# A change to a kernel

A Trainium2 kernel in raw Bass. Each change is traced through the code before it is run; then its result is given, and at the end why.

## The inputs

From the reference program:

~~~python
kernel_name = 'mk_flamingo_gated_d1_seqx_r2_279a30'
~~~

The reference program's inputs, by name, type and shape:

~~~text
x: float32 [8, 512, 512]
ctx_1024: float32 [8, 512, 512]
mask_SxS2_bk1: bool [512, 512]
g_xattn: float32 [1]
g_ffn: float32 [1]
L0_xattn_q_w: float32 [512, 512]
L0_xattn_q_b: float32 [512]
L0_xattn_k_w: float32 [512, 512]
L0_xattn_k_b: float32 [512]
L0_xattn_v_w: float32 [512, 512]
L0_xattn_v_b: float32 [512]
L0_xattn_o_w: float32 [512, 512]
L0_xattn_o_b: float32 [512]
L0_ffn_W_r: float32 [512, 512]
L0_ffn_W_k: float32 [512, 512]
L0_ffn_W_v: float32 [512, 512]
L0_ffn_mu_r: float32 [512]
L0_ffn_mu_k: float32 [512]
~~~

## The kernel

This version passes the check below. Parts that the changes do not touch are left out, as marked.

~~~python
from contextlib import ExitStack
import concourse.bass as bass
from concourse import mybir
F32 = mybir.dt.float32
F32R = mybir.dt.float32r
BF16 = mybir.dt.bfloat16
U8 = mybir.dt.uint8
I32 = mybir.dt.int32
ALU = mybir.AluOpType
ACT = mybir.ActivationFunctionType
P = 128
B, S, D = 8, 512, 512
NH, HD = 16, 32
CH = D // P
TT = S // P
GH = P // HD
GROUPS = NH // GH
TILES = GH * TT
EPS = 1e-5
SCALE = 1.0 / float(HD) ** 0.5
MASKED = 2.0 ** 100
RSQRT_MAGIC = float(0x5F3759DF)
NEWTON = 3
PARTS = 3
END = TILES + 1
def parts(kind, n, *steps):
    return {step: [(kind, n, part)] for part, step in enumerate(steps)}
T_STEPS = (7, 8, 9, 10, 11, 12, 13, 16)
PE_SIDE = [
    parts("Q", 1, 0, 1, 2) | parts("K", 1, 3, 5, 7) | parts("V", 2, 10, 13, 16),
    parts("Q", 2, 0, 1, 2) | parts("K", 2, 3, 5, 7) | parts("V", 3, 10, 13, 16),
    parts("Q", 3, 0, 1, 2) | parts("K", 3, 3, 4, 6) | {step: [("T", n, 0)] for n, step in enumerate(T_STEPS)},
    parts("Q", 4, 0, 1, 2) | parts("K", 4, 3, 4, 6) | parts("V", 0, 8, 9, 10) | parts("V", 1, 12, 14, 16),
]
def out_side(lag, r_step):
    table = [{} for _ in range(GROUPS)]
    for c in range(GROUPS):
        for step, items in PE_SIDE[c].items():
            kind, n, part = items[0]
            if kind == "T" or part == PARTS - 1:
                table[c].setdefault(min(step + 1 + (lag if kind != "V" else 0), END), []).append((kind, n))
        table[c][r_step] = [("R", (c - 1) % GROUPS)] + table[c].get(r_step, [])
    return table
HI_STEP, LO_STEP = 1, 2
HI_SIDE, LO_SIDE = out_side(0, HI_STEP), out_side(1, LO_STEP)
EARLY = LO_STEP + 1
PROLOGUE = [("T", n) for n in (4, 5, 6, 7)] + [("K", 0)] + [("T", n) for n in range(4)] + [("Q", 0), ("V", 0), ("V", 1)]
NEXT_BATCH = [("T", n) for n in range(8)] + [("Q", 4), ("K", 4), ("V", 0), ("V", 1)]
ORDER = [item for c in range(GROUPS) for item in
         [i[:2] for step in range(END) for i in PE_SIDE[c].get(step, []) if i[2] == 0] + [("R", c)]]
ORDER_LAST = [item for item in ORDER if item not in NEXT_BATCH]
SIDE_BANKS = 3
SIDE_PER_BATCH = len(ORDER)
HI_PER_BATCH, HI_PROLOGUE = (len([i for i in items if i[0] != "V"]) for items in (ORDER, PROLOGUE))
assert SIDE_PER_BATCH % SIDE_BANKS == 0
SM_RING, P_RING, S_BANKS = 4, 4, 2
HEAD = 1
DMA_HEAD = 16
STACK_DMAS = 6
UNIT = 256
UM = UNIT // P
def build(nc, x, ctx_in, mask, g_xattn, g_ffn, wq, bq, wk, bk, wv, bv, wo, bo, wr, wkk, wvv, mur, muk, ident_d, out, ctx_dram):
    keep = ExitStack()
    stage1 = ExitStack()
    stage2 = ExitStack()
    def sem(name):
        return keep.enter_context(nc.semaphore(name))
    def sb(stack, name, shape, dt=F32):
        return stack.enter_context(nc.sbuf_tensor(name, shape, dt))
    with keep:
        banks = [keep.enter_context(nc.psum_tensor(f"bank{i}", [P, 512], F32)) for i in range(8)]
        ident = sb(keep, "ident", [P, P])
        gates = sb(keep, "gates", [P, 2])
        tg = sb(keep, "tg", [P, 2])
        bq_col = sb(keep, "bq_col", [P, CH])
        bq_neg = sb(keep, "bq_neg", [P, CH])
        bk_col = sb(keep, "bk_col", [P, CH])
        mur_col = sb(keep, "mur_col", [P, CH])
        muk_col = sb(keep, "muk_col", [P, CH])
        bv_row = sb(keep, "bv_row", [P, D])
# ... lines 81 to 84 left out
        act_lo = [sb(stage1, f"{n}T_lo", [P, CH, S], F32R) for n in ("x", "c")]
        nat = [sb(stage1, f"{n}_nat", [P, TT, D]) for n in ("x", "c")]
        qk_hi = [sb(stage1, f"{n}_hi", [P, S], F32R) for n in "qk"]
        qk_lo = [sb(stage1, f"{n}_lo", [P, S], F32R) for n in "qk"]
        stack = [[sb(stage1, f"{n}_stack{s}", [3 * HD, GH, S], F32R) for n in "qk"] for s in range(2)]
        v_sb = sb(stage1, "v_sb", [P, TT, D])
        pT = sb(stage1, "pT", [P, GH, TT, S])
        neg_s = sb(stage1, "neg_s", [P, SM_RING, S])
        probs = sb(stage1, "probs", [P, P_RING, S])
        mask_big = sb(stage1, "mask_big", [P, TT, S], BF16)
        negmax = sb(stage1, "negmax", [P, TILES])
        den = sb(stage1, "den", [P, 2, TILES])
        rden = sb(stage1, "rden", [P, TILES])
        rden_rep = sb(stage1, "rden_rep", [P, TT, GH, HD])
        ctx_sb = sb(stage1, "ctx_sb", [P, 2, S])
        stats = sb(stage1, "stats", [P, TT, 6])
        mv = sb(stage1, "mv", [P, TT, 2])
        var_eps = sb(stage1, "var_eps", [P, TT])
# ... lines 103 to 141 left out
        w_hi_done, w_lo_done = sem("w_hi_done"), sem("w_lo_done")
        x_ld, c_ld = sem("x_ld"), sem("c_ld")
        bn_done, mv_done, pool_chain, xhat_done = sem("bn_done"), sem("mv_done"), sem("pool_chain"), sem("xhat_done")
        side_mm, side_hi, side_done = sem("side_mm"), sem("side_hi"), sem("side_done")
        stacked = [sem(f"stacked_head{j}") for j in range(GH)]
        s_mm, s_min, p_exp, p_tr = sem("s_mm"), sem("s_min"), sem("p_exp"), sem("p_tr")
        pt_out = [sem("pt_out_dve"), sem("pt_out_act")]
# ... lines 149 to 163 left out
        out_st = [sem("out_st0"), sem("out_st1")]
        def side_no(b, item):
            if b is None:
                return PROLOGUE.index(item)
            order = ORDER_LAST if isinstance(b, int) and b == B - 1 else ORDER
            return b * SIDE_PER_BATCH + len(PROLOGUE) + order.index(item)
        def side_bank_of(b, item):
            if b is None:
                return side_bank[PROLOGUE.index(item) % SIDE_BANKS]
            order = ORDER_LAST if isinstance(b, int) and b == B - 1 else ORDER
            return side_bank[(len(PROLOGUE) + order.index(item)) % SIDE_BANKS]
        def hi_no(b, item):
            if b is None:
                return PROLOGUE.index(item)
            order = [i for i in (ORDER_LAST if isinstance(b, int) and b == B - 1 else ORDER) if i[0] != "V"]
            return b * HI_PER_BATCH + HI_PROLOGUE + order.index(item)
        def done(number):
            return number + 1 + SIDE_BANKS
        def listed(table, b, c, step):
            return [i for i in table[c].get(step, []) if not (is_last(b) and i[:2] in NEXT_BATCH)
                    and not (c == 0 and i[:2] == ("R", GROUPS - 1))]
        def previous_r(b, c):
            return done(side_no(b, ("R", c - 1))) if c else b * SIDE_PER_BATCH + len(PROLOGUE) + SIDE_BANKS
        def is_last(b):
            return isinstance(b, int) and b == B - 1
        def tile_no(b, c, i):
            return b * (GROUPS * TILES) + (c * TILES + i)
        def where(c, i):
            c, i = c + i // TILES, i % TILES
            return c % 2, i // TT, i % TT
        def blocks(bank):
            return bank[:].rearrange("p (a t) -> p a t", a=TT)
        def apart(engine):
            engine.sem_inc(unused, 1)
        CHAIN = 3 + 4 * NEWTON
        block = keep.enter_context(nc.Block())
        @block.sync
        def _(sp):
            def load_rows(which, rows, b):
                sp.dma_start(nat[which][:], rows[bass.ds(b * S, S), :].rearrange("(t p) c -> p t c", p=P)).then_inc(
                    (x_ld, c_ld)[which], 16)
            def load_w(n, w):
                sp.dma_start(pT[:, n, :, :], w.rearrange("(a p) e -> p a e", p=P)).then_inc(w_ld[n], 16)
            sp.dma_start(ident[:], ident_d).then_inc(ident_ld, 16)
            load_rows(1, ctx_in, 0)
            load_rows(0, x, 0)
            load_w(1, wk)
            for t, a in ((bq_col, bq), (bk_col, bk)):
                sp.dma_start(t[:], a).then_inc(bias_ld, 16)
            load_w(0, wq)
            load_w(2, wv)
            sp.dma_start(mask_u8, mask.rearrange("(t p) k -> p t k", p=P)).then_inc(mask_ld, 16)
            sp.dma_start(bv_row[:], bv.to_broadcast([P, D])).then_inc(bv_ld, 16)
            for t, a in ((mur_col, mur), (muk_col, muk)):
                sp.dma_start(t[:], a).then_inc(small_ld, 16)
            sp.dma_start(gates[:, 0:1], g_xattn.to_broadcast([P, 1])).then_inc(small_ld, 16)
            sp.dma_start(gates[:, 1:2], g_ffn.to_broadcast([P, 1])).then_inc(small_ld, 16)
            sp.dma_start(tgbo[:], bo.to_broadcast([P, D])).then_inc(small_ld, 16)
            def stack_rows(b, kind, n, bands, source, heads=range(GH)):
                dst = stack[n % 2]["QK".index(kind)]
                for j in heads:
                    for band in bands:
                        sp.dma_start(dst[HD * band:HD * (band + 1), j, :].bitcast(F32),
                                     source[HD * j:HD * (j + 1), :].bitcast(F32)).then_inc(stacked[j], 16)
            def stack_group(b, kind, n):
                if kind == "Q":
                    sp.wait_ge(side_hi, hi_no(b, (kind, n)) + 1)
                    apart(sp)
                    stack_rows(b, kind, n, (0, 1), qk_hi[0])
                sp.wait_ge(side_done, done(side_no(b, (kind, n))))
                apart(sp)
                if kind == "Q":
                    stack_rows(b, kind, n, (2,), qk_lo[0])
                else:
                    for j in range(GH):
                        stack_rows(b, kind, n, (0, 2), qk_hi[1], (j,))
                        stack_rows(b, kind, n, (1,), qk_lo[1], (j,))
            stack_group(None, "K", 0)
            stack_group(None, "Q", 0)
            def batch(b):
                for c in range(GROUPS):
                    for step in range(END + 1):
                        for kind, n in listed(LO_SIDE, b, c, step) + [("R", c)] * (c == GROUPS - 1 and step == END):
                            if kind == "Q":
                                sp.wait_ge(s_mm, tile_no(b, c, 0) + HEAD)
                                apart(sp)
                            if kind in "QK":
                                stack_group(b, kind, n)
                            if kind == "R":
                                sp.wait_ge(side_done, done(side_no(b, (kind, n))))
                                apart(sp)
                                sp.dma_start(ctx_dram[bass.ds(b * D + n * P, P), :], ctx_sb[:, n % 2, :]).then_inc(
                                    ctx_st[n % 2], 16)
                    if c == 0 and not is_last(b):
                        sp.wait_ge(side_mm, b * SIDE_PER_BATCH + len(PROLOGUE))
                        apart(sp)
                        load_rows(0, x, b + 1)
                        load_rows(1, ctx_in, b + 1)
                    if c == 2 and is_last(b):
                        sp.wait_ge(side_mm, side_no(b, ("K", 3)) + 1)
                        apart(sp)
                        for n, w in enumerate((wo, wkk, wr, wvv)):
                            if n >= 2:
                                sp.wait_ge(w2_lo_done, n - 1)
                            sp.dma_start(w2_raw[:, n % 2], w.rearrange("(a p) e -> p a e", p=P)).then_inc(w2_ld[n % 2], 16)
            with sp.Fori(0, B - 1) as b:
                batch(b)
            batch(B - 1)
            for s in range(2):
                sp.wait_ge(ctx_st[s], 16 * 2 * B + DMA_HEAD)
            def load_unit(b, h):
                sp.dma_start(c_raw[:, h], ctx_dram[bass.ds(b * D, D), :].rearrange("(a p) t -> p a t", p=P)[
                    :, :, h * UNIT:(h + 1) * UNIT]).then_inc(c2_ld[h], 16)
                sp.dma_start(x_in[:, h], x[bass.ds(b * S + h * UNIT, UNIT), :].rearrange(
                    "(m p) c -> p m c", p=P)).then_inc(x2_ld[h], 16)
            load_unit(0, 0)
            load_unit(0, 1)
            def step2(b, h):
                if not is_last(b):
                    sp.wait_ge(c2_lo, b * 2 + h + 1)
                    apart(sp)
                    sp.wait_ge(x1_done, (b * 2 + h + 1) * UM)
                    apart(sp)
                    load_unit(b + 1, h)
                sp.wait_ge(o_done, b * 2 + h + 1 + HEAD)
                apart(sp)
                sp.dma_start(out[bass.ds(b * S + h * UNIT, UNIT), :].rearrange("(m p) c -> p m c", p=P),
                             o_sb[:, h]).then_inc(out_st[h], 16)
# ... lines 292 to 299 left out
        def _(pe):
            def one_term(part, dst, w_hi, w_lo, r_hi, r_lo, lhs, rhs):
                left, right = ((w_hi, r_lo), (w_lo, r_hi), (w_hi, r_hi))[part]
                for a in range(CH):
                    mm = nc.tensor.matmul(dst, lhs(left, a), rhs(right, a), start=(part == 0 and a == 0),
                                          stop=(part == PARTS - 1 and a == CH - 1))
                return mm
            def three_terms(*operands):
                for part in range(PARTS):
                    mm = one_term(part, *operands)
                return mm
            def side(b, kind, n, part):
                item = (kind, n)
                bank = side_bank_of(b, item)
                if part == 0:
                    pe.wait_ge(side_done, side_no(b, item) + 1)
                if kind == "T":
                    of = 0 if b is None else b + 1
                    if n < TT:
                        pe.wait_ge(xhat_done, of * TT + n + 1)
                    else:
                        pe.wait_ge(c_ld, of * 16 + 16)
                    rows = nat[n // TT][:, n % TT, :]
                    for a in range(CH):
                        mm = nc.tensor.transpose(bank[:, a * P:(a + 1) * P], rows[:, a * P:(a + 1) * P], ident[:])
                if kind in "QK":
                    which = "QK".index(kind)
                    if n in (0, 4) and part == 0:
                        pe.wait_ge(side_done, done(side_no(b, ("T", TT * which + TT - 1))))
                    cols = slice((n % 4) * P, (n % 4 + 1) * P)
                    mm = one_term(part, bank[:], w1_hi[which], w1_lo[which], act_hi[which], act_lo[which],
                                  lambda w, a: w[:, a, cols], lambda r, a: r[:, a, :])
                if kind == "V":
                    share = 2 * PARTS * CH // PARTS
                    for at in range(part * share, (part + 1) * share):
                        k, term, a = at // (PARTS * CH), at // CH % PARTS, at % CH
                        keys = 2 * (n % 2) + k
                        left, right = ((act_hi[1], w1_lo[2]), (act_lo[1], w1_hi[2]), (act_hi[1], w1_hi[2]))[term]
                        mm = nc.tensor.matmul(bank[:, k * UNIT:(k + 1) * UNIT], left[:, a, keys * P:(keys + 1) * P],
                                              right[:, a, n // 2 * UNIT:(n // 2 + 1) * UNIT],
                                              start=(term == 0 and a == 0), stop=(term == PARTS - 1 and a == CH - 1))
                if kind == "R":
                    pe.wait_ge(rden_ready, b * GROUPS + n + 1 + HEAD)
# ... lines 343 to 347 left out
            def scores(b, c, i):
                slot, j, q = where(c, i)
                if i % TT == 0:
                    pe.wait_ge(stacked[j], (b * GROUPS + c + i // TILES + 1) * STACK_DMAS * 16)
                pe.wait_ge(s_min, tile_no(b, c, i) + 1)
                nc.tensor.matmul(s_bank[i % S_BANKS][:], stack[slot][0][:, j, q * P:(q + 1) * P],
                                 stack[slot][1][:, j, :], start=True, stop=True).then_inc(s_mm, 1)
            def transpose_probs(b, c, i):
                pe.wait_ge(p_exp, tile_no(b, c, i) + 1 + SM_RING)
                pe.wait_ge(pt_out[i % 2], b * (GROUPS * TILES // 2) + (c * TILES + i) // 2 + HEAD)
                for a in range(TT):
                    mm = nc.tensor.transpose(pt_bank[i % 2][:, a * P:(a + 1) * P],
                                             probs[:, i % P_RING, a * P:(a + 1) * P], ident[:])
                mm.then_inc(p_tr, 1)
            def context(b, c):
                for s in range(2):
                    pe.wait_ge(pt_out[s], (b * GROUPS + c + 1) * (TILES // 2) + HEAD)
                pe.wait_ge(side_done, previous_r(b, c))
                for a in range(TT):
                    for j in range(GH):
                        head = c * GH + j
                        nc.tensor.matmul(pv_bank[j * HD:(j + 1) * HD, :], v_sb[:, a, head * HD:(head + 1) * HD],
                                         pT[:, j, a, :], start=(a == 0), stop=(a == TT - 1))
            pe.wait_ge(ident_ld, 16)
            for kind, n in PROLOGUE:
                if kind != "T":
                    pe.wait_ge(w_lo_done, 1 + "KQV".index(kind))
                for part in range(1 if kind == "T" else PARTS):
                    side(None, kind, n, part)
            for i in range(2):
                scores(0, 0, i)
            def batch(b):
                for c in range(GROUPS):
                    for i in range(TILES):
                        if not (is_last(b) and c == GROUPS - 1 and i + 2 >= TILES):
                            scores(b, c, i + 2)
                        for kind, n, part in listed(PE_SIDE, b, c, i):
                            side(b, kind, n, part)
                        transpose_probs(b, c, i)
                    for kind, n, part in listed(PE_SIDE, b, c, TILES):
                        side(b, kind, n, part)
                    context(b, c)
                    side(b, "R", c, 0)
# ... lines 391 to 393 left out
            def o_proj(b, h):
                u = b * 2 + h
                pe.wait_ge(c2_lo, u + 1)
                pe.wait_ge(x1_done, u * UM)
                for m in range(UM):
                    three_terms(o_bank[m][:], c_hi, c_lo, w2_hi[0], w2_lo[0],
                                lambda w, a: w[:, a, m * P:(m + 1) * P], lambda r, a: r[:, a, :]).then_inc(o_mm, 1)
            def transposes(b, h):
                u = b * 2 + h
                pe.wait_ge(kact_done, u * UM + HEAD)
                for m in range(UM):
                    pe.wait_ge(xh_done, u * UM + m + 1)
                    for a in range(CH):
                        mm = nc.tensor.transpose(k_bank[m][:, a * P:(a + 1) * P], xh[:, m, a * P:(a + 1) * P], ident[:])
                    mm.then_inc(t_mm, 1)
            def k_proj(b, h):
                pe.wait_ge(mixlo_done[0], b * 2 + h + 1)
                for m in range(UM):
                    for half in range(2):
                        n = 2 * m + half
                        mm = three_terms(k_bank[m][:, half * UNIT:(half + 1) * UNIT], w2_hi[1], w2_lo[1],
                                         mix_hi[0], mix_lo[0], lambda w, a: w[:, a, n * P:(n + 1) * P],
                                         lambda r, a: r[:, a, :])
                    mm.then_inc(k_mm, 1)
            def r_proj(b, h):
                u = b * 2 + h
                pe.wait_ge(mixlo_done[1], u + 1)
                pe.wait_ge(recept_done, u * UM + HEAD)
                for m in range(UM):
                    three_terms(r_bank[m][:], mix_hi[1], mix_lo[1], w2_hi[2], w2_lo[2],
                                lambda w, a: w[:, a, m * P:(m + 1) * P], lambda r, a: r[:, a, :]).then_inc(r_mm, 1)
            def v_proj(b, h):
                u = b * 2 + h
                pe.wait_ge(kactlo_done, u + 1 + HEAD)
                pe.wait_ge(y_done, u * UM + HEAD)
                for m in range(UM):
                    three_terms(v_bank[m][:], kact_hi, kact_lo, w2_hi[3], w2_lo[3],
                                lambda w, a: w[:, a, m * P:(m + 1) * P], lambda r, a: r[:, a, :]).then_inc(v_mm, 1)
# ... lines 432 to 435 left out
            def step2(b, h):
                k_proj(b, h)
                r_proj(b, h)
                if h == 0:
                    transposes(b, 1)
                elif not is_last(b):
                    transposes(b + 1, 0)
                v_proj(b, h)
                if not is_last(b):
                    o_proj(b + 1, h)
            with pe.Fori(0, B - 1) as b:
# ... lines 447 to 451 left out
        def _(act):
            def split_w(n):
                act.wait_ge(w_ld[n], 16)
                nc.scalar.mul(w1_hi[n][:], pT[:, n], -SCALE if n == 0 else 1.0).then_inc(w_hi_done, 1)
            def side(b, kind, n):
                item = (kind, n)
                bank = side_bank_of(b, item)
                if kind == "V":
                    return
                if kind == "Q" and n:
                    for copied in stacked:
                        act.wait_ge(copied, (b * GROUPS + n) * STACK_DMAS * 16)
                if kind == "R":
                    act.wait_ge(ctx_st[n % 2], (b * 2 + n // 2) * 16 + DMA_HEAD)
                act.wait_ge(side_mm, side_no(b, item) + 1)
                if kind == "T":
                    t = n % TT
                    nc.scalar.copy(act_hi[n // TT][:, :, t * P:(t + 1) * P], blocks(bank)).then_inc(side_hi, 1)
                if kind in "QK":
                    which = "QK".index(kind)
                    bias = (bq_neg, bk_col)[which][:, n % 4:n % 4 + 1]
                    nc.scalar.activation(qk_hi[which][:], bank[:], ACT.Identity, bias=bias).then_inc(side_hi, 1)
                if kind == "R":
                    nc.scalar.copy(ctx_sb[:, n % 2, :], bank[:]).then_inc(side_hi, 1)
            def exp(b, c, i):
                if i == TILES:
                    act.wait_ge(rden_ready, b * GROUPS + c + HEAD)
                act.wait_ge(s_min, tile_no(b, c, i) + 1 + S_BANKS)
                act.wait_ge(p_tr, tile_no(b, c, i) + 1)
                g = (c + i // TILES) % 2
                k = i % TILES
                nc.scalar.activation(probs[:, i % P_RING, :], neg_s[:, i % SM_RING, :], ACT.Exp,
                                     bias=negmax[:, k:k + 1], scale=-1.0,
                                     accum_out=den[:, g, k:k + 1]).then_inc(p_exp, 1)
            def probs_out(b, c, i):
                _, j, q = where(c, i)
                act.wait_ge(p_tr, tile_no(b, c, i) + 1 + P_RING)
                nc.scalar.copy(pT[:, j, :, q * P:(q + 1) * P], blocks(pt_bank[i % 2])).then_inc(pt_out[1], 1)
            for kind, n in PROLOGUE:
# ... lines 491 to 496 left out
                if kind == "Q":
                    act.wait_ge(consts, 1)
                side(None, kind, n)
                if kind == "Q":
                    act.wait_ge(small_ld, 16 * 5)
                    nc.scalar.activation(tg[:], gates[:], ACT.Tanh).then_inc(consts, 1)
            exp(0, 0, 0)
            def tile_step(b, c, i):
                if not (is_last(b) and c == GROUPS - 1 and i + 1 >= TILES):
                    exp(b, c, i + 1)
                for kind, n in listed(HI_SIDE, b, c, i):
                    side(b, kind, n)
                if i % 2:
                    probs_out(b, c, i)
            def early_steps(b):
                for i in range(EARLY):
                    tile_step(b, 0, i)
                    if i == HI_STEP and not isinstance(b, int):
                        side(b - 1, "R", GROUPS - 1)
            def batch(b):
                for c in range(GROUPS):
                    for i in range(EARLY if c == 0 else 0, TILES):
                        tile_step(b, c, i)
                        if is_last(b) and c == GROUPS - 1 and i in (2, 5, 8, 11):
                            n = (i - 2) // 3
                            act.wait_ge(w2_ld[n % 2], 16 * (n // 2 + 1))
                            nc.scalar.copy(w2_hi[n][:], w2_raw[:, n % 2]).then_inc(w2_hi_done, 1)
                    for kind, n in listed(HI_SIDE, b, c, END):
                        side(b, kind, n)
                if not is_last(b):
                    early_steps(b + 1)
            early_steps(0)
# ... lines 529 to 532 left out
            def context_hi(b, h):
                act.wait_ge(c2_ld[h], b * 16 + 16)
                act.wait_ge(o_mm, (b * 2 + h) * UM)
                nc.scalar.copy(c_hi[:], c_raw[:, h]).then_inc(c2_hi, 1)
            def xT_out(b, h):
                u = b * 2 + h
                if h == 1:
                    act.wait_ge(xT_done, u * UM)
                    nc.scalar.copy(xT[:, 1, :, 0:1], xT[:, 0, :, UNIT:UNIT + 1]).then_inc(carry_done, 1)
                for m in range(UM):
                    act.wait_ge(t_mm, u * UM + m + 1)
                    nc.scalar.copy(xT[:, h, :, 1 + m * P:1 + (m + 1) * P], blocks(k_bank[m])).then_inc(xT_done, 1)
            def mixed_hi(b, h, n):
                act.wait_ge(mix_done[n], (b * 2 + h + 1) * CH)
                nc.scalar.copy(mix_hi[n][:], mix[n][:]).then_inc(mixhi_done[n], 1)
            def step2(b, h):
                u = b * 2 + h
                for m in range(UM):
                    act.wait_ge(kact_done, u * UM + HEAD)
                    act.wait_ge(k_mm, u * UM + m + 1)
                    nc.scalar.activation(relu[:, m], k_bank[m][:], ACT.Relu).then_inc(relu_done, 1)
                act.wait_ge(kact_done, (u + 1) * UM + HEAD)
                nc.scalar.copy(kact_hi[:].rearrange("p a t -> p (a t)"),
                               kact[:].rearrange("p m d -> p (m d)")).then_inc(kacthi_done, 1)
                if not is_last(b):
                    context_hi(b + 1, h)
                act.wait_ge(y_done, u * UM + HEAD)
                for m in range(UM):
                    act.wait_ge(r_mm, u * UM + m + 1)
                    nc.scalar.activation(recept[:, m], r_bank[m][:], ACT.Sigmoid).then_inc(recept_done, 1)
                if not (h and is_last(b)):
                    nb, nh = (b, 1) if h == 0 else (b + 1, 0)
                    xT_out(nb, nh)
                    mixed_hi(nb, nh, 0)
                    mixed_hi(nb, nh, 1)
            context_hi(0, 0)
            context_hi(0, 1)
            xT_out(0, 0)
            mixed_hi(0, 0, 0)
            mixed_hi(0, 0, 1)
            with act.Fori(0, B - 1) as b:
                step2(b, 0)
                step2(b, 1)
            step2(B - 1, 0)
            step2(B - 1, 1)
        @block.vector
        def _(dve):
            def split_w(n):
                dve.wait_ge(w_hi_done, 1 + (1, 0, 2).index(n))
                nc.vector.scalar_tensor_tensor(out=w1_lo[n][:], in0=pT[:, n], scalar=-SCALE if n == 0 else 1.0,
                                               in1=w1_hi[n][:], op0=ALU.mult, op1=ALU.subtract).then_inc(w_lo_done, 1)
            def layer_stats(b):
                dve.wait_ge(x_ld, b * 16 + 16)
                dve.wait_ge(mv_done, b * TT)
                dve.wait_ge(xhat_done, b * TT)
                for t in range(TT):
                    nc.vector.bn_stats(stats[:, t, :], nat[0][:, t, :]).then_inc(bn_done, 1)
                for t in range(TT):
                    dve.wait_ge(bn_done, b * TT + t + 1)
                    apart(dve)
                    nc.vector.bn_aggr(mv[:, t, :], stats[:, t, :]).then_inc(mv_done, 1)
            def side(b, kind, n):
                item = (kind, n)
                bank = side_bank_of(b, item)
                if kind == "V":
                    dve.wait_ge(side_mm, side_no(b, item) + 1)
                    cols = slice(n // 2 * UNIT, (n // 2 + 1) * UNIT)
                    nc.vector.tensor_tensor(v_sb[:, 2 * (n % 2):2 * (n % 2) + 2, cols],
                                            bank[:].rearrange("p (k e) -> p k e", k=2),
                                            bv_row[:, None, cols].to_broadcast([P, 2, UNIT]), ALU.add).then_inc(side_done, 1)
                    return
                dve.wait_ge(side_hi, hi_no(b, item) + 1)
                if kind == "T":
                    w, t = n // TT, slice(n % TT * P, (n % TT + 1) * P)
                    nc.vector.tensor_tensor(act_lo[w][:, :, t], blocks(bank), act_hi[w][:, :, t],
                                            ALU.subtract).then_inc(side_done, 1)
                if kind in "QK":
                    which = "QK".index(kind)
                    bias = (bq_neg, bk_col)[which][:, n % 4:n % 4 + 1]
                    nc.vector.scalar_tensor_tensor(out=qk_lo[which][:], in0=bank[:], scalar=bias, in1=qk_hi[which][:],
                                                   op0=ALU.add, op1=ALU.subtract).then_inc(side_done, 1)
                if kind == "R":
                    nc.vector.tensor_tensor(ctx_sb[:, n % 2, :], pv_bank[:], ctx_sb[:, n % 2, :],
                                            ALU.mult).then_inc(side_done, 1)
            def mask_and_min(b, c, i):
                _, _, q = where(c, i)
                k = i % TILES
                dve.wait_ge(s_mm, tile_no(b, c, i) + 1 + HEAD)
                dve.wait_ge(p_exp, tile_no(b, c, i) + 1)
                apart(dve)
                nc.vector.tensor_tensor_reduce(neg_s[:, i % SM_RING, :], s_bank[i % S_BANKS][:], mask_big[:, q, :], 1.0,
                                               3e38, ALU.add, ALU.min, negmax[:, k:k + 1]).then_inc(s_min, 1)
            def probs_out(b, c, i):
                _, j, q = where(c, i)
                dve.wait_ge(p_tr, tile_no(b, c, i) + 1 + P_RING)
                nc.vector.tensor_copy(pT[:, j, :, q * P:(q + 1) * P], blocks(pt_bank[i % 2])).then_inc(pt_out[0], 1)
            def reciprocals(b, c):
                g = b * GROUPS + c
                dve.wait_ge(p_exp, (g + 1) * TILES + SM_RING)
                dve.wait_ge(rden_ready, g + HEAD)
                nc.vector.reciprocal(rden[:], den[:, c % 2, :]).then_inc(rden_calc, 1)
                dve.wait_ge(rden_calc, g + 1)
                src = rden[:].rearrange("p (j q) -> p q j", j=GH)[:, :, :, None].to_broadcast([P, TT, GH, HD])
                nc.vector.tensor_copy(rden_rep[:], src).then_inc(rden_ready, 1)
            for kind, n in PROLOGUE:
                if kind == "K":
                    layer_stats(0)
                    split_w(1)
                    split_w(0)
                    dve.wait_ge(pool_chain, CHAIN)
                    for t in range(TT):
                        nc.vector.tensor_scalar(nat[0][:, t, :], nat[0][:, t, :], mv[:, t, 0:1], rstd[:, t:t + 1],
                                                ALU.subtract, ALU.mult).then_inc(xhat_done, 1)
                    split_w(2)
                if kind == "Q":
                    dve.wait_ge(consts, 1)
                side(None, kind, n)
                if kind == "Q":
                    dve.wait_ge(mask_ld, 16)
                    nc.vector.tensor_scalar(mask_big[:], mask_u8, MASKED, None, ALU.mult).then_inc(mask_done, 1)
                    dve.wait_ge(bv_ld, 16)
            dve.wait_ge(consts, 2)
            nc.vector.tensor_scalar(tgbo[:], tgbo[:], tg[:, 0:1], None, ALU.mult).then_inc(consts, 1)
            dve.wait_ge(mask_done, 1)
            for i in range(2):
                mask_and_min(0, 0, i)
            def tile_step(b, c, i):
                if not (is_last(b) and c == GROUPS - 1 and i + 2 >= TILES):
                    mask_and_min(b, c, i + 2)
                for kind, n in listed(LO_SIDE, b, c, i):
                    side(b, kind, n)
                if i % 2 == 0:
                    probs_out(b, c, i)
            def early_steps(b):
                for i in range(EARLY):
                    tile_step(b, 0, i)
                    if i == LO_STEP and not isinstance(b, int):
                        side(b - 1, "R", GROUPS - 1)
            def batch(b):
                for c in range(GROUPS):
                    for i in range(EARLY if c == 0 else 0, TILES):
                        tile_step(b, c, i)
                        if c == 1 and i == 3 and not is_last(b):
                            layer_stats(b + 1)
                        if is_last(b) and c == GROUPS - 1 and i in (2, 5, 8, 11):
                            n = (i - 2) // 3
                            dve.wait_ge(w2_hi_done, n + 1)
                            nc.vector.tensor_tensor(w2_lo[n][:], w2_raw[:, n % 2], w2_hi[n][:],
                                                    ALU.subtract).then_inc(w2_lo_done, 1)
                    reciprocals(b, c)
                    for kind, n in listed(LO_SIDE, b, c, END):
                        side(b, kind, n)
                if not is_last(b):
                    early_steps(b + 1)
            early_steps(0)
            with dve.Fori(0, B - 1) as b:
                batch(b)
            batch(B - 1)
            side(B - 1, "R", GROUPS - 1)
            def context_lo(b, h):
                dve.wait_ge(c2_hi, b * 2 + h + 1)
                nc.vector.tensor_tensor(c_lo[:], c_raw[:, h], c_hi[:], ALU.subtract).then_inc(c2_lo, 1)
            def residual1(b, h):
                u = b * 2 + h
                dve.wait_ge(xb_done, u + 1)
                if not (isinstance(b, int) and b == 0):
                    dve.wait_ge(o_done, u - 1 + HEAD)
                for m in range(UM):
                    dve.wait_ge(o_mm, u * UM + m + 1)
                    nc.vector.scalar_tensor_tensor(out=x1[:, h, m], in0=o_bank[m][:], scalar=tg[:, 0:1],
                                                   in1=x_in[:, h, m], op0=ALU.mult, op1=ALU.add).then_inc(x1_done, 1)
                dve.wait_ge(mv2_done, u * UM)
                dve.wait_ge(xh_done, u * UM)
                for m in range(UM):
                    dve.wait_ge(x1_done, u * UM + m + 1)
                    nc.vector.bn_stats(stats2[:, m, :], x1[:, h, m]).then_inc(bn2_done, 1)
                for m in range(UM):
                    dve.wait_ge(bn2_done, u * UM + m + 1)
                    apart(dve)
                    nc.vector.bn_aggr(mv2[:, m, :], stats2[:, m, :]).then_inc(mv2_done, 1)
            def normalise2(b, h):
                u = b * 2 + h
                dve.wait_ge(pool_chain2, (u + 1) * CHAIN)
                dve.wait_ge(t_mm, u * UM)
                for m in range(UM):
                    nc.vector.tensor_scalar(xh[:, m], x1[:, h, m], mv2[:, m, 0:1], rstd2[:, m:m + 1],
                                            ALU.subtract, ALU.mult).then_inc(xh_done, 1)
            def mixes(b, h):
# ... lines 721 to 724 left out
                dve.wait_ge(mix_done[1], u * CH)
                nc.vector.tensor_tensor(diff[:], xT[:, h, :, 1:1 + UNIT], xT[:, h, :, 0:UNIT],
                                        ALU.subtract).then_inc(diff_done, 1)
                dve.wait_ge(diff_done, u + 1)
                for n, mu in ((0, muk_col), (1, mur_col)):
                    dve.wait_ge(mixlo_done[n], u)
                    for a in range(CH):
                        nc.vector.scalar_tensor_tensor(out=mix[n][:, a], in0=diff[:, a], scalar=mu[:, a:a + 1],
                                                       in1=xT[:, h, a, 0:UNIT], op0=ALU.mult,
                                                       op1=ALU.add).then_inc(mix_done[n], 1)
                mixed_lo(b, h, 0)
            def mixed_lo(b, h, n):
                dve.wait_ge(mixhi_done[n], b * 2 + h + 1)
                nc.vector.tensor_tensor(mix_lo[n][:], mix[n][:], mix_hi[n][:], ALU.subtract).then_inc(mixlo_done[n], 1)
            def step2(b, h):
                u = b * 2 + h
                more = not (h and is_last(b))
                nb, nh = (b, 1) if h == 0 else (b + 1, 0)
                if more:
                    residual1(nb, nh)
                mixed_lo(b, h, 1)
                dve.wait_ge(kactlo_done, u + HEAD)
                for m in range(UM):
                    dve.wait_ge(relu_done, u * UM + m + 1)
                    nc.vector.scalar_tensor_tensor(out=kact[:, m], in0=k_bank[m][:], scalar=0.0, in1=relu[:, m],
                                                   op0=ALU.max, op1=ALU.mult).then_inc(kact_done, 1)
                dve.wait_ge(kacthi_done, u + 1)
                nc.vector.tensor_tensor(kact_lo[:].rearrange("p a t -> p (a t)"), kact[:].rearrange("p m d -> p (m d)"),
                                        kact_hi[:].rearrange("p a t -> p (a t)"), ALU.subtract).then_inc(kactlo_done, 1)
                if more:
                    normalise2(nb, nh)
                if not is_last(b):
                    context_lo(b + 1, h)
                if more:
                    mixes(nb, nh)
                dve.wait_ge(out_st[h], b * 16 + DMA_HEAD)
                for m in range(UM):
                    dve.wait_ge(v_mm, u * UM + m + 1)
                    dve.wait_ge(recept_done, u * UM + m + 1 + HEAD)
                    nc.vector.scalar_tensor_tensor(out=o_sb[:, h, m], in0=v_bank[m][:], scalar=tg[:, 1:2],
                                                   in1=recept[:, m], op0=ALU.mult, op1=ALU.mult).then_inc(y_done, 1)
            dve.wait_ge(c2_ld[0], 16)
            nc.vector.memset(xT[:, 0, :, 0:1], 0.0).then_inc(mask_done, 1)
            dve.wait_ge(mask_done, 2)
            context_lo(0, 0)
# ... lines 770 to 781 left out
        def _(pool):
            for ring, length in ((side_done, SIDE_BANKS), (s_min, S_BANKS), (p_exp, SM_RING), (p_tr, P_RING)):
                pool.sem_inc(ring, length)
            for signal in (s_mm, *pt_out, rden_ready, kact_done, y_done, recept_done, kactlo_done, o_done):
# ... lines 786 to 788 left out
            def inverse_root(base, sem_, var, ve, y, t):
                n = [0]
                def link(ins):
                    n[0] += 1
                    ins.then_inc(sem_, 1)
                    pool.wait_ge(sem_, base + n[0])
                    apart(pool)
                link(nc.gpsimd.tensor_scalar(ve, var, EPS, None, ALU.add))
                link(nc.gpsimd.tensor_scalar(t.bitcast(I32), ve.bitcast(I32), -0.5, RSQRT_MAGIC, ALU.mult, ALU.add))
                link(nc.gpsimd.tensor_copy(y, t))
# ... lines 799 to 803 left out
            def normalise(b):
                pool.wait_ge(mv_done, (b + 1) * TT)
                apart(pool)
                inverse_root(b * CHAIN, pool_chain, mv[:, :, 1], var_eps[:], rstd[:], newton[:])
                if isinstance(b, int):
                    return
                for t in range(TT):
                    nc.gpsimd.tensor_scalar(nat[0][:, t, :], nat[0][:, t, :], mv[:, t, 0:1], rstd[:, t:t + 1],
                                            ALU.subtract, ALU.mult).then_inc(xhat_done, 1)
            normalise(0)
            with pool.Fori(0, B - 1) as b:
                normalise(b + 1)
            def add_bias(b, h):
                pool.wait_ge(x2_ld[h], b * 16 + 16)
                nc.gpsimd.tensor_tensor(x_in[:, h], x_in[:, h], tgbo[:, None, :].to_broadcast([P, UM, D]),
                                        ALU.add).then_inc(xb_done, 1)
            def inverse_root2(b, h):
                u = b * 2 + h
                pool.wait_ge(mv2_done, (u + 1) * UM)
                apart(pool)
                inverse_root(u * CHAIN, pool_chain2, mv2[:, :, 1], var_eps2[:], rstd2[:], newton2[:])
            def step2(b, h):
                u = b * 2 + h
                if not (h and is_last(b)):
                    inverse_root2(*((b, 1) if h == 0 else (b + 1, 0)))
                if not is_last(b):
                    add_bias(b + 1, h)
                pool.wait_ge(y_done, (u + 1) * UM + HEAD)
                nc.gpsimd.tensor_tensor(o_sb[:, h], o_sb[:, h], x1[:, h], ALU.add).then_inc(o_done, 1)
# ... lines 833 to 841 left out
def kernel(x, ctx_1024, mask_SxS2_bk1, g_xattn, g_ffn, L0_xattn_q_w, L0_xattn_q_b, L0_xattn_k_w, L0_xattn_k_b,
# ... lines 843 to 847 left out
    def turned(w):
        return np.ascontiguousarray(np.asarray(w).T)
    def columns(v):
        return np.ascontiguousarray(np.asarray(v).reshape(CH, P).T)
    def row(v):
        return np.asarray(v).reshape(1, -1)
# ... lines 854 to 867 left out
    args = [nc.dram_tensor(name, a.shape, mybir.dt.from_np(a.dtype), kind="ExternalInput").ap()
            for name, a in arrays.items()]
    out = nc.dram_tensor("out", (B * S, D), F32, kind="ExternalOutput").ap()
    ctx_dram = nc.dram_tensor("ctx_dram", (B * D, S), F32, kind="Internal").ap()
# ... lines 872 to 875 left out
~~~

## The check

Each version is built for the chip and then run in the instruction-level simulator with its race detector on. The run must end, and the outputs must be finite and agree with the reference within bounds. A version can fail by a data race, a semaphore race, a deadlock, NaN or inf, wrong values, a read of memory that it has not written, or a refusal by the build. The simulator fills memory that was never written with NaN and refuses most reads of bytes that still belong to an earlier tile. The race detector takes semaphore waits and drains, with what follows from them, as order. Queue order serves between TensorE's matmuls and transposes, except in the row-tile case below; on another engine it does not order a compute instruction's write after an earlier compute instruction's read, whatever the distance. It also counts as data races, when nothing orders them, two engines on one PSUM bank and 32-partition quadrant, reads included; two matmuls from different row tiles of one tiling mode into one bank and quadrant; and two Pool instructions in which different Q7 cores both read or both write the same 16 partitions, the cores being counted from each operand's start partition. A wait on an engine's compute instruction covers its earlier compute instructions. Most reads of SBUF or PSUM bytes last written under another tensor's name are refused, padding included.

## Change 1, to the kernel above

~~~diff
--- before.py
+++ after.py
@@ -25,7 +25,7 @@
 END = TILES + 1
 def parts(kind, n, *steps):
     return {step: [(kind, n, part)] for part, step in enumerate(steps)}
-T_STEPS = (7, 8, 9, 10, 11, 12, 13, 16)
+T_STEPS = (7, 8, 10, 11, 12, 13, 15, 16)
 PE_SIDE = [
     parts("Q", 1, 0, 1, 2) | parts("K", 1, 3, 5, 7) | parts("V", 2, 10, 13, 16),
     parts("Q", 2, 0, 1, 2) | parts("K", 2, 3, 5, 7) | parts("V", 3, 10, 13, 16),
@@ -219,27 +219,37 @@
             sp.dma_start(gates[:, 0:1], g_xattn.to_broadcast([P, 1])).then_inc(small_ld, 16)
             sp.dma_start(gates[:, 1:2], g_ffn.to_broadcast([P, 1])).then_inc(small_ld, 16)
             sp.dma_start(tgbo[:], bo.to_broadcast([P, D])).then_inc(small_ld, 16)
-            def stack_rows(b, kind, n, bands, source, heads=range(GH)):
+            def stack_rows(kind, n, bands, source, heads):
                 dst = stack[n % 2]["QK".index(kind)]
                 for j in heads:
                     for band in bands:
                         sp.dma_start(dst[HD * band:HD * (band + 1), j, :].bitcast(F32),
                                      source[HD * j:HD * (j + 1), :].bitcast(F32)).then_inc(stacked[j], 16)
-            def stack_group(b, kind, n):
-                if kind == "Q":
-                    sp.wait_ge(side_hi, hi_no(b, (kind, n)) + 1)
-                    apart(sp)
-                    stack_rows(b, kind, n, (0, 1), qk_hi[0])
-                sp.wait_ge(side_done, done(side_no(b, (kind, n))))
+            def stack_q_hi(b, n, heads):
+                sp.wait_ge(side_hi, hi_no(b, ("Q", n)) + 1)
                 apart(sp)
-                if kind == "Q":
-                    stack_rows(b, kind, n, (2,), qk_lo[0])
-                else:
-                    for j in range(GH):
-                        stack_rows(b, kind, n, (0, 2), qk_hi[1], (j,))
-                        stack_rows(b, kind, n, (1,), qk_lo[1], (j,))
-            stack_group(None, "K", 0)
-            stack_group(None, "Q", 0)
+                stack_rows("Q", n, (0, 1), qk_hi[0], heads)
+            def stack_q_lo(b, n, heads):
+                sp.wait_ge(side_done, done(side_no(b, ("Q", n))))
+                apart(sp)
+                stack_rows("Q", n, (2,), qk_lo[0], heads)
+            def stack_k(b, n, heads):
+                sp.wait_ge(side_done, done(side_no(b, ("K", n))))
+                apart(sp)
+                for j in heads:
+                    stack_rows("K", n, (0, 2), qk_hi[1], (j,))
+                    stack_rows("K", n, (1,), qk_lo[1], (j,))
+            def stack_group(b, n):
+                stack_q_hi(b, n, (0, 1, 2))
+                stack_q_lo(b, n, (0, 1, 2))
+                stack_k(b, n, (0,))
+                stack_q_hi(b, n, (3,))
+                stack_q_lo(b, n, (3,))
+                stack_k(b, n, (1, 2, 3))
+            stack_k(None, 0, range(GH))
+            for j in range(GH):
+                stack_q_hi(None, 0, (j,))
+                stack_q_lo(None, 0, (j,))
             def batch(b):
                 for c in range(GROUPS):
                     for step in range(END + 1):
@@ -247,8 +257,7 @@
                             if kind == "Q":
                                 sp.wait_ge(s_mm, tile_no(b, c, 0) + HEAD)
                                 apart(sp)
-                            if kind in "QK":
-                                stack_group(b, kind, n)
+                                stack_group(b, n)
                             if kind == "R":
                                 sp.wait_ge(side_done, done(side_no(b, (kind, n))))
                                 apart(sp)
@@ -581,12 +590,13 @@
                 dve.wait_ge(w_hi_done, 1 + (1, 0, 2).index(n))
                 nc.vector.scalar_tensor_tensor(out=w1_lo[n][:], in0=pT[:, n], scalar=-SCALE if n == 0 else 1.0,
                                                in1=w1_hi[n][:], op0=ALU.mult, op1=ALU.subtract).then_inc(w_lo_done, 1)
-            def layer_stats(b):
-                dve.wait_ge(x_ld, b * 16 + 16)
-                dve.wait_ge(mv_done, b * TT)
+            def row_stats(b, t):
+                if t == 0:
+                    dve.wait_ge(x_ld, b * 16 + 16)
+                    dve.wait_ge(mv_done, b * TT)
+                nc.vector.bn_stats(stats[:, t, :], nat[0][:, t, :]).then_inc(bn_done, 1)
+            def mean_and_variance(b):
                 dve.wait_ge(xhat_done, b * TT)
-                for t in range(TT):
-                    nc.vector.bn_stats(stats[:, t, :], nat[0][:, t, :]).then_inc(bn_done, 1)
                 for t in range(TT):
                     dve.wait_ge(bn_done, b * TT + t + 1)
                     apart(dve)
@@ -636,7 +646,9 @@
                 nc.vector.tensor_copy(rden_rep[:], src).then_inc(rden_ready, 1)
             for kind, n in PROLOGUE:
                 if kind == "K":
-                    layer_stats(0)
+                    for t in range(TT):
+                        row_stats(0, t)
+                    mean_and_variance(0)
                     split_w(1)
                     split_w(0)
                     dve.wait_ge(pool_chain, CHAIN)
@@ -672,8 +684,10 @@
                 for c in range(GROUPS):
                     for i in range(EARLY if c == 0 else 0, TILES):
                         tile_step(b, c, i)
-                        if c == 1 and i == 3 and not is_last(b):
-                            layer_stats(b + 1)
+                        if c == 1 and 3 <= i < 3 + TT and not is_last(b):
+                            row_stats(b + 1, i - 3)
+                        if c == 1 and i == 3 + TT and not is_last(b):
+                            mean_and_variance(b + 1)
                         if is_last(b) and c == GROUPS - 1 and i in (2, 5, 8, 11):
                             n = (i - 2) // 3
                             dve.wait_ge(w2_hi_done, n + 1)
~~~

### Trace

1. The hunks in the diff's order.
   - `T_STEPS` goes from (7,8,9,10,11,12,13,16) to (7,8,10,11,12,13,15,16). It feeds `PE_SIDE[2]`, then `HI_SIDE[2]` and `LO_SIDE[2]`: side banks, `act_hi`, `act_lo`, `side_mm`, `side_hi`, `side_done`.
   - SP: `stack_rows` loses `b`; `stack_group` becomes `stack_q_hi`, `stack_q_lo`, `stack_k` with heads in a new order. Buffers `stack`, `qk_hi`, `qk_lo`; semaphore `stacked[j]`.
   - SP batch: the K copies move to the Q entry.
   - DVE: `layer_stats` splits into `row_stats` and `mean_and_variance`; `stats`, `mv`, `bn_done`, `mv_done`.
   - DVE prologue calls both; the batch calls rows at c=1, i=3..6, the aggregate at i=7.

2. Tables. GH=4 and TT=4, so TILES=16 and END=17. `out_side` stores each T at `min(step + 1 + (lag if kind != "V" else 0), END)`.
   - PE: T0..T7 at 7, 8, 10, 11, 12, 13, 15, 16.
   - HI (lag 0): 8, 9, 11, 12, 13, 14, 16, 17.
   - LO (lag 1): 9, 10, 12, 13, 14, 15, 17, 17.
   `ORDER` walks PE steps 0..16, so its sequence is unchanged: c=2 gives Q3, K3, T0..T7, R2. Its length is 24, divisible by 3. The builder's printed assert holds.

3. Question: does every engine visit every key? PE runs i=0..15, then `listed(PE_SIDE, b, c, TILES)`, so it visits 16. DVE runs `tile_step` for 0..15, then `listed(LO_SIDE, b, c, END)`; T6 and T7 both sit at 17 in that order, so both are visited. SP runs `range(END + 1)`, every step. ACT runs `for i in range(EARLY if c == 0 else 0, TILES)`, which ends at 15, then `listed(HI_SIDE, b, c, END)`, which is 17. Key 16 is never read on ACT. The old table had HI keys 14 and 17 for the last two T, and V entries at HI do nothing. The new T6 sits at HI key 16, so ACT never issues its copy into `act_hi` nor its `side_hi` increment.

4. Follow this with numbers in batch 0, c=2. The prologue has 12 items, 10 of them not V. Side numbers: T6 = 12+16 = 28, T7 = 29, R2 = 30. Hi numbers: eight items precede T0 (Q1, K1, R0, Q2, K2, R1, Q3, K3), so T6 = 24, T7 = 25, R2 = 26. After T5, `side_hi` is 24.
   PE at step 15 waits `side_done` ≥ 29, that is 26 items done (through T3); at step 16 it waits ≥ 30, through T4. DVE finishes T4 at step 14 and T5 at step 15, so PE gets through both. The `side_mm` increment is in the omitted tail of PE `side`; the printed waits number it one per item.
   ACT at END runs T7: `act.wait_ge(side_mm, side_no(b, item) + 1)` is 30, met. `side_hi` becomes 25.

5. DVE at c=2 runs `reciprocals`, then END. T6 waits `side_hi` ≥ 25, which the T7 copy has met, so it subtracts stale `act_hi` columns from T6's bank: finite, but wrong. Those columns were written in the prologue, so this is no unwritten read. PE's T6 is ordered through ACT's wait on 30. Then T7 waits `side_hi` ≥ 26, and the count is 25.

6. Question: can ACT reach a later `side_hi` increment while DVE stands there? The next non-V items ACT meets are R2 at c=3 step HI_STEP=1. PE could produce R2: it waits `side_done` ≥ 31, while DVE's T6 makes it 3+29 = 32, and `reciprocals` ran before END.
   ACT at c=3, i=0: `exp(b, c, 1)` needs `s_min` for tile 49. DVE already ran `mask_and_min` for tiles 48 and 49, at c=2, i=14 and 15. `HI_SIDE[3]` has nothing at 0.
   ACT at i=1: `tile_step` calls `exp(b, c, 2)` before the sides. `tile_no` is 50, so `act.wait_ge(s_min, tile_no(b, c, i) + 1 + S_BANKS)` is 53. The supply is 2 from Pool plus 50 tiles (0..49) = 52. Tile 50's minimum comes from DVE at c=3, i=0, behind the blocked T7. ACT stops before R2, and DVE waits for R2's increment. The cycle is closed, with no other producer of `side_hi` or `s_min`.
   SP does not increment either semaphore. The lines omitted at ACT's loop launch cannot add a visit inside the printed `batch`.

7. Does stacking race before c=2 is reached? Per head the count stays 2+1+2+1 = 6 DMAs, so 96 per group. For Q1, SP waits `s_mm` ≥ `tile_no(b, c, 0) + HEAD`; the score reads of the previous group are complete, so slot (c+1)%2 is free for both Q and K. Head 3's Q copy now follows the K wait. `qk_hi[0]` is overwritten only by the next Q on ACT, which waits all `stacked` at (b*4+n)*96; the next K on ACT comes after that wait, and DVE's `qk_lo` writes follow it through `side_hi`. Every read precedes these. The Trainium skill's DMA page requires the full completion count; every `stacked` wait names a full total of the DMAs issued so far, so partial completions cannot satisfy it.

8. Could moving K behind the Q entry stall SP? For c=0, Q1 is at LO step 4 and K1's PE part ends at step 7, HI 8, LO 9. None of these waits on stack slot 1. Scores need slot 1 head 0 at i=14 (`i + 2` = 16). K1 is ready by then, and head 0 is still complete before head 3. In the prologue K is copied first, then each Q head; hi and lo each wait on their own counts. This closes.

9. Stats. `row_stats(b+1, 0)` waits `x_ld` and `mv_done` ≥ (b+1)*4, so earlier `bn_aggr` reads of `stats` are finished before the overwrite. The moved `xhat_done` wait still precedes `bn_aggr`, which overwrites `mv` that Pool reads. Each aggregate still waits `bn_done`. Pool writes `nat[0]` only after `mv_done` covers all four rows. No race here.

10. Ranking. The stacking and statistics edits close on their waits. The missing ACT step is certain on every schedule in batch 0, c=2. Its stale T6 operand would only become wrong values in a later batch's output, and the run cannot get that far: DVE waits for `side_hi` 26 while ACT waits for `s_min` 53. The forecast is a hang.

Verdict before the run: it deadlocks (chance of passing: 2 in 100).

### Result

The version deadlocked.

~~~text
DeadlockException: Deadlock detected!
simulate(): machine quiescent with 16 timeline(s) still parked — deadlock:
  Core 0: DVE waits for ACT, ACT waits for DVE.
  The program has branches, so an instruction said to be still to come may never run.
  Core 0: DVE is stuck at I-4854 (TensorTensor, kernel.py:617): side_hi (Sem120) is 25 and must be >= 26. ACT I-3343 (Activation, kernel.py:482) adds 1 on each pass of its loop, and ACT is stuck in that loop at I-3707; 28 more instructions would add to it.
  Core 0: ACT is stuck at I-3707 (EventSemaphore, just before kernel.py:492): s_min (Sem127) is 52 and must be >= 53. DVE I-6229 (ISA, kernel.py:633) adds 1 on each pass of its loop, and DVE is stuck in that loop at I-4854; 122 more instructions would add to it.
  Core 0: PL is stuck at I-5745 (EventSemaphore, just before kernel.py:810): 
~~~

## Trying a fix

Step 3 found this fault and steps 4 to 6 its consequence: T6 lies at `HI_SIDE` key 16, which ACT never lists, so `side_hi` is 25 against DVE's 26 while ACT waits at `s_min` 52 against 53. DVE likewise skips key 16; filing due steps from TILES on under END repairs both.

~~~diff
--- before.py
+++ after.py
@@ -39,5 +39,6 @@
             kind, n, part = items[0]
             if kind == "T" or part == PARTS - 1:
-                table[c].setdefault(min(step + 1 + (lag if kind != "V" else 0), END), []).append((kind, n))
+                due = step + 1 + (lag if kind != "V" else 0)
+                table[c].setdefault(END if due >= TILES else due, []).append((kind, n))
         table[c][r_step] = [("R", (c - 1) % GROUPS)] + table[c].get(r_step, [])
     return table
~~~

T6 moves from HI key 16 to 17, before T7, so ACT issues both copies at END and `side_hi` reaches 26. PE's T6, T7 and R2 need DVE's T3, T4 and T5, all served by tile step 15, so no new cycle appears. `T_STEPS` stays as changed, and the sequence of `ORDER` as it was. The remaining risk is that the reordered stack copies or split statistics hide a race in later groups; their printed waits appear to cover it. Chance of passing: 91 in 100.

The patched version passed the check.

The pass confirms that T6's copy is now issued and that no later deadlock or race was hidden behind it. The patch cures the fault, adds no wait and keeps every line of change 1; it gives up only a separate ACT step for T6, which now shares END with T7. DVE's key 16 was empty, so that half is preventive and untested. The stacking and statistics hunks were not tested alone, and nothing was run on a chip.

## Why change 1 failed

The rule comes from the code: a wait needs its increment issued, and a table key needs a loop that visits it. In the passing kernel the T steps 13 and 16 gave HI keys 14 and 17, so no T fell between the tile loop and END. A chip would hang as well, since the waits are the program's own.

The trace in hindsight. The forecast of a hang was right. Step 3 decided it and steps 4 to 6 gave the counts.

The stale operand that step 5 found has the same cause, and the patched version does not have it, because T6's copy is issued before T7's. The pass also agrees with steps 7 to 9 on the stacking and statistics edits, which that version keeps. One reason in step 7 is false, though its conclusion stands: PE's `stacked` wait for head 3 of a group may be reached when the next group's copies are already issued, so it does not always name the total issued so far. It is safe because SP issues those copies only after `side_hi` for the next Q, and ACT makes that Q only after its own waits on every `stacked` have counted the current group's DMAs in full. Step 4 rested on the left-out tail of PE `side` for the `side_mm` increment, and said so.

To carry over. When a schedule table's steps are moved, list every derived key per engine and check that each engine's loops visit it, above all the keys between the last loop index and the end marker.
